# A change to a kernel

A Trainium2 kernel in raw Bass for eight cores. Each change is traced through the code before it is run; then its result is given, and at the end why.

## The inputs

From the reference program:

~~~python
kernel_name = 'mk_flamingo_gated_d2_seqx_r4_c56b54'
~~~

The reference program's inputs, by name, type and shape, before any split over the cores:

~~~text
x: float32 [16, 112, 256]
ctx_768: float32 [16, 375, 192]
mask_BxS2_bk0: bool [16, 375]
g_xattn: float32 [2]
g_ffn: float32 [2]
L0_xattn_ln_x_g: float32 [192]
L0_xattn_ln_x_b: float32 [192]
L0_xattn_ln_l_g: float32 [256]
L0_xattn_ln_l_b: float32 [256]
L0_xattn_qn_g: float32 [64]
L0_xattn_kn_g: float32 [64]
L0_xattn_Wq: float32 [256, 256]
L0_xattn_Wkv: float32 [512, 192]
L0_xattn_Wlkv: float32 [512, 256]
L0_xattn_Wo: float32 [256, 256]
L0_xattn_bo: float32 [256]
L0_ffn_gate_query: float32 [16, 256]
L0_ffn_log_temp: float32 []
L0_ffn_w1: float32 [16, 256, 1024]
L0_ffn_b1: float32 [16, 1024]
L0_ffn_w2: float32 [16, 1024, 256]
L0_ffn_b2: float32 [16, 256]
L1_xattn_Wq: float32 [256, 256]
L1_xattn_bq: float32 [256]
L1_xattn_Wk: float32 [192, 256]
L1_xattn_bk: float32 [256]
L1_xattn_Wv: float32 [192, 256]
L1_xattn_bv: float32 [256]
L1_xattn_Wo: float32 [256, 256]
L1_xattn_bo: float32 [256]
L1_ffn_attn_norm_w: float32 [256]
L1_ffn_ffn_norm_w: float32 [256]
L1_ffn_wq: float32 [256, 256]
L1_ffn_wk: float32 [256, 256]
L1_ffn_wv: float32 [256, 256]
L1_ffn_wo: float32 [256, 256]
L1_ffn_router_w: float32 [256, 8]
L1_ffn_w1: float32 [8, 256, 512]
L1_ffn_w3: float32 [8, 256, 512]
L1_ffn_w2: float32 [8, 512, 256]
L1_ffn_freqs_cis: float32 [512, 16]
~~~

## The kernel

This version passes the check below. Parts that the changes do not touch are left out, as marked.

~~~python
from contextlib import ExitStack
import concourse.bass as bass
from concourse import mybir
F32 = mybir.dt.float32
F16 = mybir.dt.float16
U8 = mybir.dt.uint8
ALU = mybir.AluOpType
ACT = mybir.ActivationFunctionType
AX = mybir.AxisListType
CORES = 8
B_ALL = 16
B = B_ALL // CORES
S, D = 112, 256
# ... lines 14 to 16 left out
DC = D // 128
# ... lines 18 to 20 left out
PAD = 32
HG = 128 // PAD
E0, F0, CAP = 16, 1024, 64
SINKHORN = 6
E1, F1, TOP = 8, 512, 2
W0 = D * F0 // 128
W1 = 2 * D
RING, PIECES, STAGES = 4, 2, 4
# ... lines 29 to 38 stand in the diff
NEG = -1e9
MASKED = 1e30
FAR = 2.0 ** 100
COLS, ROWS = {}, {}
for _name, _n in (("lnx_g", 2), ("lnx_b", 2), ("lnl_g", 2), ("lnl_b", 2),
# ... lines 44 to 57 left out
class Chain:
    def __init__(self, eng, sem, base=0):
        self.eng, self.sem, self.base, self.n = eng, sem, base, 0
    def __call__(self, instruction):
        self.n += 1
        instruction.then_inc(self.sem, 1)
        self.eng.wait_ge(self.sem, self.base + self.n)
class Core:
    def __init__(self, nc, inputs, out):
        self.nc, self.inp, self.out = nc, inputs, out
# ... lines 68 to 74 left out
        at = COLS[name][0] + c
        return self.cols[0:parts, at:at + n]
    def row(self, name, c=0, n=None, parts=S):
        at, width = ROWS[name]
        return self.rows[0:parts, at + c:at + c + (width - c if n is None else n)]
class Stage:
    def __init__(self, core, name):
        self.core, self.nc, self.name, self.stack = core, core.nc, name, ExitStack()
# ... lines 83 to 87 left out
    def sb(self, name, shape, dt=F32):
        return self.stack.enter_context(self.nc.sbuf_tensor(f"{self.name}_{name}", shape, dt))
    def bank(self, name, dt=F32, cols=512):
        return self.stack.enter_context(self.nc.psum_tensor(f"{self.name}_{name}", [128, cols], dt))
    def sem(self, name):
        self.core.spent.append(self.nc.alloc_semaphore(name=f"{self.name}_{name}"))
        return self.core.spent[-1]
def after(eng, sem, value):
    if not (isinstance(value, int) and value <= 0):
        eng.wait_ge(sem, value)
# ... lines 98 to 128 left out
def xa0_banks():
# ... lines 130 to 136 left out
    for n, event in enumerate(e for e in XA0_PE if e not in banks):
# ... lines 138 to 142 left out
def l0_xattn_stage(core):
    nc, inp = core.nc, core.inp
    def keep(name, shape, dt=F32):
        return core.stack.enter_context(nc.sbuf_tensor(name, shape, dt))
    core.stored = core.stack.enter_context(nc.semaphore("stored"))
    core.x = keep("x_tokens", [S, B, D])
    core.x_sums = keep("x_sums", [S, B, 6])
    core.ident = keep("ident", [128, 128])
    core.cols = keep("cols", [128, NCOLS])
    core.rows = keep("rows", [128, NROWS])
    core.half = keep("minus_half", [128, 64])
    core.identh = keep("ident_half", [128, 128], F16)
# ... lines 155 to 162 stand in the diff
    core.ctx = core.w0_stack.enter_context(nc.sbuf_tensor("ctx", [CP, B, CT, CD], F32))
    core.cT1 = core.w0_stack.enter_context(nc.sbuf_tensor("xa1_cT", [CF, B, 2, 2, C], F16))
    core.w1kv = core.w_staged[0:CF, STAGES - 1, 0:2 * W1].rearrange("p (c n) -> p c n", c=2)
    core.w1_hi, core.w1_lo = (core.w_first[0:CF, RING - 1, z, 0:2 * W1].rearrange("p (c n) -> p c n", c=2) for z in range(2))
    with Stage(core, "xa0") as st:
# ... lines 168 to 200 left out
        (x_in, rows_in, cols_in, ident_in, wkv_in, wl_in, wo_in, mask_in, gate_ready, half_ready, stats, var_ready,
# ... lines 202 to 205 left out
         hT_ready, wo_written, x_updated, gate_query_in, gates_in, gains_in) = (st.sem(n) for n in
# ... lines 207 to 213 left out
        core.first_in = [st.sem(f"first_in{n}") for n in range(STAGES)]
        core.second_in = [st.sem(f"second_in{n}") for n in range(RING)]
        core.high = {engine: st.sem(f"high_{engine}") for engine in ("act", "dve")}
        core.low = st.sem("low")
        core.w1_in, core.w1_hi_ready, core.w1_lo_ready, core.rT_written, core.rT_hi, core.rT_lo = (
            st.sem(n) for n in "w1_in w1_hi_ready w1_lo_ready rT_written rT_hi rT_lo".split())
        kT_ready = (kT_act, kT_dve)
        pT_ready = {"act": pT_act, "dve": pT_dve}
        at = xa0_at
# ... lines 223 to 239 left out
        with nc.Block() as block:
            @block.sync
            def _(sp):
# ... lines 243 to 246 left out
                sp.dma_start(core.ident[:], inp["ident"]).then_inc(ident_in, 16)
                sp.dma_start(wkv[:], inp["w0kv"].rearrange("(c p) n -> p c n", p=CF)).then_inc(wkv_in, 16)
                context(1)
                sp.dma_start(wl[:], inp["w0l"].rearrange("(c p) n -> p c n", p=128)).then_inc(wl_in, 16)
# ... lines 251 to 254 left out
                sp.dma_start(core.w1kv, inp["w1kv"].rearrange("(c p) n -> p c n", p=CF)).then_inc(core.w1_in, 16)
# ... lines 256 to 258 left out
                sp.dma_start(wo[:], inp["w0o"].rearrange("(c p) n -> p c n", p=128)).then_inc(wo_in, 16)
# ... lines 260 to 267 left out
            def _(pool):
# ... lines 269 to 281 left out
                pool.tensor_tensor(core.w1_lo, core.w1kv, core.w1_hi, ALU.subtract).then_inc(core.w1_lo_ready, 1)
# ... lines 283 to 285 left out
            def _(dve):
# ... lines 287 to 296 left out
                for what, b, j in XA0_DVE:
# ... lines 298 to 303 left out
                    if what == "cn":
                        dve.wait_ge(rstd_ready, 2 if b == 0 else 4)
                        for t in range(CT):
                            dve.tensor_scalar(cn[:, b, t, :], ctx[:, b, t, :], cmom[:, b, t, 0:1], crstd[:, b, t:t + 1],
                                              ALU.subtract, ALU.mult).then_inc(cn_ready, 1)
# ... lines 309 to 324 left out
                    if what == "xn":
# ... lines 326 to 330 left out
                        dve.tensor_scalar(xn[:, b, :], core.x[:, b, :], xmom[:, b, 0:1], xrstd[:, b:b + 1],
                                          ALU.subtract, ALU.mult).then_inc(xn_ready, 1)
# ... lines 333 to 415 left out
                    if what == "rT":
                        dve.wait_ge(core.rT_hi, at("rT", b, j))
                        dve.tensor_tensor(core.cT1[:, b, j, 1, :], bank_of("rT", b, j)[0:CF, 0:C], core.cT1[:, b, j, 0, :],
                                          ALU.subtract).then_inc(core.rT_lo, 1)
                    if what == "wo":
# ... lines 421 to 426 left out
                        dve.scalar_tensor_tensor(out=xn[:, b, :], in0=bank_of("wo", b, 0)[0:S, 0:D], scalar=core.gate[0:S, 0:1],
                                                 in1=bo[:], op0=ALU.mult, op1=ALU.add).then_inc(x_updated, 1)
                        dve.wait_ge(x_updated, 2 * at("wo", b) - 1)
                        dve.tensor_tensor(core.x[:, b, :], core.x[:, b, :], xn[:, b, :], ALU.add).then_inc(x_updated, 1)
                        dve.wait_ge(x_updated, 2 * at("wo", b))
                        dve.bn_stats(core.x_sums[:, b, :], core.x[:, b, :])
            @block.scalar
            def _(act):
                act.dma_start(core.x[:], inp["x"].rearrange("b s d -> s b d")).then_inc(x_in, 16)
                act.dma_start(core.rows[:, 0:4], inp["rows"][:, 0:4].broadcast_to([128, 4])).then_inc(gates_in, 16)
                act.dma_start(core.cols[:], inp["cols"]).then_inc(cols_in, 16)
# ... lines 438 to 442 left out
                for what, b, j in XA0_ACT:
                    if what == "split":
                        split_high(core, act, EARLY[j])
                    if what == "whigh":
                        act.wait_ge(core.w1_in, 16)
                        act.activation(core.w1_hi, core.w1kv, ACT.Copy).then_inc(core.w1_hi_ready, 1)
# ... lines 449 to 462 left out
                    if what == "kv":
                        act.wait_ge(kv_written, at("kv", b, j))
                        act.activation(kv[:, b, j, :], bank_of("kv", b, j)[0:CP, :], ACT.Copy).then_inc(kv_ready, 1)
# ... lines 466 to 618 left out
def load_second(core, sp, e, used=None):
# ... lines 620 to 623 left out
def wait_split(core, eng, e):
    eng.wait_ge(core.low, (e + 1) * PIECES)
def split_high(core, eng, j, used=None):
    e, p = divmod(j, PIECES)
    at = slice(p * W0 // PIECES, (p + 1) * W0 // PIECES)
# ... lines 629 to 634 left out
def split_low(core, eng, j):
    e, p = divmod(j, PIECES)
    at = slice(p * W0 // PIECES, (p + 1) * W0 // PIECES)
    eng.wait_ge(core.high[HIGH_BY[j]], HIGH_BY[:j + 1].count(HIGH_BY[j]))
    eng.tensor_tensor(core.w_first[:, e % RING, 1, at], core.w_staged[:, e % STAGES, at], core.w_first[:, e % RING, 0, at],
                      ALU.subtract).then_inc(core.low, 1)
# ... lines 641 to 652 left out
    def keep(name, shape, dt=F32):
        return core.xa1_stack.enter_context(core.nc.sbuf_tensor(name, shape, dt, side="right"))
    core.q1, core.q2 = (keep(n, [S, B, H1 // HG, HG * DIAGONAL], F16) for n in ("q1", "q2"))
    core.causal_heads, core.ident_scaled = (keep(n, [S, HG * S], F16) for n in ("causal_heads", "ident_scaled"))
class ContextPrep:
    def __init__(self, core, st, kept):
        nc = core.nc
        def keep(name, shape, dt=F32):
            return core.xa1_stack.enter_context(nc.sbuf_tensor(name, shape, dt, side="right"))
        self.core, self.inp = core, core.inp
        core.k1, core.k2 = (keep(n, [128, B, H1 // HG, C], F16) for n in ("k1", "k2"))
        core.v = keep("v", [CP, B, CT, H1, 2 * VW], F16)
        core.xa1_wq, core.xa1_wo = (keep(n, [128, DC, D]) for n in ("xa1_wq", "xa1_wo"))
        self.khi, self.klo = (kept(n, [128, B, DC, C], F16) for n in ("khi", "klo"))
        self.banks = [st.bank(f"front{n}") for n in range(FRONT_BANKS)]
        core.k_moved = st.sem("k_moved")
        (self.rest_in, self.k_written, self.k_hi, self.k_lo, self.k2_filled, self.v_written, self.v_hi, self.v_lo) = (
            st.sem(n) for n in "rest_in k_written k_hi k_lo k2_filled v_written v_hi v_lo".split())
# ... lines 671 to 674 left out
    def load(self, sp):
        for dst, src in ((self.core.xa1_wq, "w1q"), (self.core.xa1_wo, "w1o")):
            sp.dma_start(dst[:], self.inp[src].rearrange("(c p) n -> p c n", p=128)).then_inc(self.rest_in, 16)
    def terms(self):
        high, low = self.core.w1_hi, self.core.w1_lo
        return [(c, w, z) for c in range(2) for w, z in ((high, 0), (high, 1), (low, 0))]
    def place_keys(self, sp, i):
        first, second = slice(i * PAD, i * PAD + HD1), slice(i * PAD + HD1, (i + 1) * PAD)
# ... lines 683 to 686 left out
    def pe(self, pe, event, part=None):
# ... lines 688 to 692 left out
        bank, cT, terms = self.bank(event), self.core.cT1, self.terms()
# ... lines 694 to 716 left out
    def dve(self, dve, event):
        what, b, j = event
        n, bank = self.at(*event), self.bank(event)
        if what == "k":
            dve.wait_ge(self.k_hi, n)
            dve.scalar_tensor_tensor(out=self.klo[:, b, j, :], in0=bank[:, 0:C], scalar=self.core.col("bk", j),
                                     in1=self.khi[:, b, j, :], op0=ALU.add, op1=ALU.subtract).then_inc(self.k_lo, 1)
        if what == "v":
            dve.wait_ge(self.v_hi, n)
            dve.tensor_tensor(self.core.v[:, b, j, :, VW:VW + HD1], bank[0:CP, 0:D].rearrange("p (h d) -> p h d", d=HD1),
                              self.core.v[:, b, j, :, 0:HD1], ALU.subtract).then_inc(self.v_lo, 1)
def routing_stage(core, keep):
    nc, inp = core.nc, core.inp
    BE = B * E0
    core.norm_hi = keep("norm_hi", [S, B, D], F16)
    core.norm_lo = keep("norm_lo", [S, B, D], F16)
    core.place = keep("place", [S, BE])
    core.gates = keep("gates", [S, BE])
    core.b1 = keep("b1", [128, E0, F0 // 128])
    core.b2 = keep("b2", [128, E0, D])
    with Stage(core, "route") as st:
        core.biases_in = st.sem("biases_in")
# ... lines 739 to 761 left out
        (dve_step, normed, hi_ready, xT_written, xT_act, xT_dve, logits_written, d_ready, e_ready, s_ready, l_ready, t_ready,
         tT_written, um_ready, kernelT_ready, kernel_written, kernel_ready, u_ready, v_ready, vp_written, up_written,
         scaled_ready, affT_written, order_ready, place_written, tscale, var_ready, rstd_ready) = (
            st.sem(n) for n in "dve_step normed hi_ready xT_written xT_act xT_dve logits_written d_ready e_ready s_ready l_ready "
# ... lines 766 to 769 left out
        with nc.Block() as block:
            @block.sync
            def _(sp):
                prep.load(sp)
                sp.dma_start(core.b1[:].rearrange("p e f -> p (e f)"), inp["b1"]).then_inc(core.biases_in, 16)
# ... lines 775 to 788 left out
            def _(dve):
# ... lines 790 to 796 left out
                for b in range(B):
                    dve.tensor_scalar(xn[:, b, :], core.x[:, b, :], moments[:, b, 0:1], rstd[:, b:b + 1],
                                      ALU.subtract, ALU.mult).then_inc(normed, 1)
                dve.wait_ge(xT_written, B)
                dve.tensor_copy(xT[:, 1, :], xTb[1]).then_inc(xT_dve, 1)
                dve.tensor_copy(core.norm_hi[:], xn[:]).then_inc(hi_ready, 1)
                prep.dve(dve, ("k", 0, 0))
                dve.wait_ge(hi_ready, 1)
                dve.tensor_tensor(core.norm_lo[:], xn[:], core.norm_hi[:], ALU.subtract)
                dve.wait_ge(logits_written, 1)
                first = by_batch(logits[0:S, 0:BE])
                step(dve.tensor_reduce(m[:], first, AX.X, ALU.max))
                dve.tensor_tensor(by_batch(d[:]), first, widen(m[:], 2, E0), ALU.subtract).then_inc(d_ready, 1)
# ... lines 810 to 812 left out
                dve.scalar_tensor_tensor(out=by_batch(t[:]), in0=by_batch(d[:]), scalar=invt[:], in1=widen(ln[:], 2, E0),
                                         op0=ALU.mult, op1=ALU.subtract).then_inc(t_ready, 1)
# ... lines 815 to 852 left out
            def _(act):
# ... lines 854 to 856 left out
                act.activation(xT[:, 0, :], xTb[0], ACT.Copy).then_inc(xT_act, 1)
# ... lines 858 to 868 left out
                act.activation(kernel[:], kernelb, ACT.Copy).then_inc(kernel_ready, 1)
# ... lines 870 to 916 left out
def experts0_stage(core, keep):
    nc = core.nc
    FC = F0 // 128
# ... lines 920 to 923 left out
    with Stage(core, "ex0") as st:
# ... lines 925 to 931 left out
        y = st.sb("y", [SLOTS, 2, 2, D], F16)
# ... lines 933 to 935 left out
        yb = st.bank("yb")
        sc = [st.bank(f"sc{b}") for b in range(B)]
        pickTb = [bank[:].bitcast(F16) for bank in sc]
        (const, pick_ready, gat_written, xT_ready, gates_written, slot_gate_ready, pickT_written, pickT_ready,
         hid_written, h_ready, y_written, yf_ready, yhi_ready, ylo_ready, sc_written, x_updated, causal_in) = (st.sem(n) for n in
            "const pick_ready gat_written xT_ready gates_written slot_gate_ready pickT_written pickT_ready "
            "hid_written h_ready y_written yf_ready yhi_ready ylo_ready sc_written x_updated causal_in".split())
        three = ((0, 0), (0, 1), (1, 0))
        with nc.Block() as block:
            @block.sync
            def _(sp):
                for e in range(RING, E0):
                    if e - RING + LOADED_EARLY < E0:
                        load_first(core, sp, e - RING + LOADED_EARLY)
                    load_second(core, sp, e, y_written)
# ... lines 951 to 958 stand in the diff
            def _(pool):
                for j in range(EARLY.stop, E0 * PIECES):
                    split_low(core, pool, j)
                    if j in ARRAYS_AFTER:
# ... lines 963 to 969 left out
            def _(dve):
                place = core.place[:].rearrange("p (b e) -> p e b", e=E0)
                for first, last in ((0, 1), (1, E0)):
                    n = last - first
                    dve.tensor_tensor(pick[:, first:last, :, :],
                                      core.row("iota").unsqueeze(1).unsqueeze(1).broadcast_to([S, n, B, CAP]),
                                      widen(place[:, first:last, :], 3, CAP), ALU.is_equal).then_inc(pick_ready, 1)
# ... lines 977 to 979 left out
                dve.tensor_tensor(gates16[:, :, 1:2], gates, gates16[:, :, 0:1], ALU.subtract).then_inc(const, 1)
                def outputs(e):
                    dve.wait_ge(y_written, e + 1)
                    dve.tensor_tensor(yf[:, e % 2, :], yb[0:SLOTS, 0:D], core.b2[:, e, :], ALU.add).then_inc(yf_ready, 1)
# ... lines 984 to 1006 left out
                for b in range(B):
                    dve.wait_ge(sc_written, E0)
                    dve.tensor_tensor(core.x[:, b, :], core.x[:, b, :], sc[b][0:S, 0:D], ALU.add).then_inc(x_updated, 1)
                for b in range(B):
                    dve.wait_ge(x_updated, b + 1)
                    dve.bn_stats(core.x_sums[:, b, :], core.x[:, b, :])
            @block.scalar
            def _(act):
# ... lines 1015 to 1024 left out
                for i in range(E0 + 1):
                    if i < E0:
                        for f in range(FC):
                            act.wait_ge(hid_written, FC * i + HALF_F * (f // HALF_F + 1))
# ... lines 1029 to 1046 left out
            def _(pe):
# ... lines 1048 to 1057 left out
                def hidden(e):
# ... lines 1059 to 1061 left out
                    for f in range(FC):
# ... lines 1063 to 1066 left out
                        terms = [(c, a, z) for c in range(DC) for a, z in three]
# ... lines 1068 to 1071 left out
                def outputs(e):
                    pe.wait_ge(core.second_in[e % RING], 16 * (e // RING + 1))
                    pe.wait_ge(h_ready, FC * (e + 1))
# ... lines 1075 to 1080 left out
                    last.then_inc(y_written, 1)
# ... lines 1082 to 1092 left out
                for i in range(E0 + 2):
# ... lines 1094 to 1097 left out
                    if i == 0:
                        pe.wait_ge(const, 2)
                        pe.wait_ge(pick_ready, 2)
                        for e in range(E0):
                            for b in range(B):
                                last = pe.matmul(yb[b * CAP:(b + 1) * CAP, 2 * e:2 * e + 2], pick[:, e, b, :],
# ... lines 1104 to 1110 left out
                            last.then_inc(pickT_written, 1)
                    if 1 <= i <= E0:
                        outputs(i - 1)
                    if i >= 2:
# ... lines 1115 to 1138 stand in the diff
def attention_order():
    fill = {(0, 0): [("cq", 1, 0)], (2, 3): [("cnorm", 0, 0)], (4, 3): [("cnorm", 0, 1)],
            (5, 0): [("chT", 0, 0), ("chT", 0, 1)], (5, 1): [("cwo", 0, 0), ("cwo", 0, 1)], (5, 2): [("sln", 0, 0), ("turns", 0, 0)],
            (6, 1): [("sxr", 0, 0)], (6, 3): [("sx", 0, 0), ("cnorm", 1, 0)], (7, 1): [("sqk", 0, 0), ("sv", 0, 0)],
            (7, 3): [("sturn", 0, 0), ("chT", 1, 0)], (8, 2): [("shalf", 0, 0)],
            (8, 3): [("sq1T", 0, 0), ("skT", 0, 0), ("cnorm", 1, 1), ("chT", 1, 1), ("cwo", 1, 0), ("cwo", 1, 1)]}
# ... lines 1145 to 1147 left out
    order = [("cx", 0, 0), ("cx", 1, 0), ("cq", 0, 0), ("cq1T", 0, 0)] + of(0, "cmax", HG, 0) + of(0, "cmax", HG, 1)
    order += [("cq1T", 0, 1)] + of(0, "cmax", HG, 2) + of(0, "cmax", HG, 3) + of(1, "cmax", HG, 0) + [("cq2T", 0, 0)]
    order += of(1, "cmax", HG, 1) + [("cq1T", 0, 2)] + of(1, "cmax", HG, 2) + of(1, "cmax", HG, 3)
    for g in range(len(groups) + 1):
        order += of(g - 1, "clow", CT, 2) + of(g, "cst", CT, 0) + of(g + 2, "cmax", HG, 0) + of(g + 1, "cq2T")
        order += fill.get((g, 0), []) + of(g, "cst", CT, 1) + of(g, "chigh", CT, 0) + of(g + 2, "cmax", HG, 1)
        order += fill.get((g, 1), []) + of(g, "clow", CT, 0) + of(g, "cst", CT, 2) + of(g, "chigh", CT, 1)
        order += of(g - 1, "cpv", HG, 0) + of(g + 2, "cmax", HG, 2) + of(g, "clow", CT, 1) + of(g - 1, "cpv", HG, 1)
        order += fill.get((g, 2), []) + of(g, "chigh", CT, 2) + of(g + 2, "cmax", HG, 3) + of(g - 1, "cpv", HG, 2)
        order += of(g + 3, "cq1T") + of(g - 1, "cpv", HG, 3) + fill.get((g, 3), [])
    order += [("sln", 1, 0), ("smax", 0, 0), ("sq1T", 0, 1), ("sxr", 1, 0), ("skT", 0, 1), ("sx", 1, 0), ("smax", 0, 1),
              ("sq2T", 0, 0), ("sq1T", 0, 2), ("sqk", 1, 0), ("sst", 0, 0), ("smax", 0, 2), ("sq2T", 0, 1), ("sv", 1, 0),
              ("sturn", 1, 0), ("sst", 0, 1), ("sq2T", 0, 2), ("shalf", 1, 0), ("sq1T", 0, 3), ("smax", 0, 3), ("spv", 0, 0),
              ("sq1T", 1, 0), ("skT", 1, 0), ("sst", 0, 2), ("sq2T", 0, 3), ("smax", 1, 0), ("skT", 1, 1), ("spv", 0, 1),
              ("sq2T", 1, 0), ("sq1T", 1, 1), ("sst", 0, 3), ("smax", 1, 1), ("spv", 0, 2), ("sst", 1, 0), ("sq2T", 1, 1),
              ("sq1T", 1, 2), ("smax", 1, 2), ("spv", 0, 3), ("sst", 1, 1), ("sout", 0, 0), ("sq2T", 1, 2), ("sq1T", 1, 3),
              ("smax", 1, 3), ("shT", 0, 0), ("sst", 1, 2), ("spv", 1, 0), ("swo", 0, 0), ("swo", 0, 1), ("sq2T", 1, 3),
              ("sst", 1, 3), ("spv", 1, 1), ("shn", 0, 0), ("spv", 1, 2), ("srouter", 0, 0), ("spv", 1, 3), ("sout", 1, 0),
# ... lines 1166 to 1168 left out
ATTENTION_BANKS = {"cst": "score", "sx": "score", "skT": "score", "sst": "score", "cmax": "top", "sqk": "top", "smax": "top",
                   "cpv": "out", "spv": "out"}
ATTENTION_BANKS.update({what: "mix" for what in ("cx", "cq", "cq1T", "cq2T", "chT", "cwo", "sq1T", "sq2T", "sv", "shT", "swo",
                                                 "shn", "srouter")})
BANK_COUNT = {"score": 2, "top": 2, "out": 1, "mix": 3}
def bank_event(what, b, j):
    if what in ("cwo", "swo"):
        return what, b, 0
    if what == "cpv":
        return what, b, j - j % (H1 // 2)
    if what == "spv":
# ... lines 1180 to 1189 stand in the diff
    NC = H1 // HG
    W = HG * S
    wq, wo, k1, k2, v = core.xa1_wq, core.xa1_wo, core.k1, core.k2, core.v
    q1, q2, causal_heads, ident_scaled = core.q1, core.q2, core.causal_heads, core.ident_scaled
    core.base = keep("base", [S, B, D])
    core.hT = keep("hT", [128, 2, DC, B * S], F16)
    core.logits = keep("logits", [S, B, E1])
    with Stage(core, "at") as st:
        s_wqk, s_wv = st.sb("s_wqk", [128, DC, 2 * D]), st.sb("s_wv", [128, DC, D])
        s_wo, router = st.sb("s_wo", [128, DC, D]), st.sb("router", [128, DC, E1])
        freqs, cosr, sinr = (st.sb(n, [S, HD1]) for n in ("freqs", "cosr", "sinr"))
        kk, sv = st.sb("kk", [S, B, 2, H1 * PAD], F16), st.sb("sv", [S, B, H1, VW])
# ... lines 1202 to 1208 left out
        q1T, q2T = (st.sb(n, [128, 4, W], F16) for n in ("q1T", "q2T"))
# ... lines 1210 to 1223 left out
        (weights_in, freqs_in, zeroed, ones_made, sums_ready, stats, var_ready, rstd_ready, const, normed, xT_written, xT_ready,
         q_written, q_step, q_ready, q1T_written, q1T_ready, max_written, m_ready, q2T_written, q2T_ready, st_written,
         probs_ready, ph_ready, pl_dve, pl_pool, pv_written, norm_step, heads_ready, hT_written, hT_ready, wo_written,
         x_updated) = (st.sem(n) for n in
# ... lines 1228 to 1231 left out
        (s_stats, s_var, s_power, turns_ready, n_ready, xr_ready, sxT_written, sxT_ready, qk_written, rot_step, rot_ready, sq1_ready,
# ... lines 1233 to 1235 left out
         hn_written, hTf_ready, hi_ready, router_written, router_read) = (st.sem(n) for n in
# ... lines 1237 to 1241 left out
        def at(what, b, j=0):
# ... lines 1243 to 1260 left out
        def low(eng, b, j):
            c, t = divmod(j, CT)
            g = NC * b + c
            eng.wait_ge(ph_ready, CT * g + t + 1)
            after(eng, pv_written, HG * (g - 1))
            eng.tensor_tensor(pl[:, g % 2, t, :], pT[:, t, :], ph[:, g % 2, t, :], ALU.subtract)\
               .then_inc(lows_made(g, t)[0], 1)
        def low_by(b, j):
            return CLOW_BY[NC * b + j // CT, j % CT]
        with nc.Block() as block:
            @block.sync
            def _(sp):
# ... lines 1273 to 1279 stand in the diff
                pool.wait_ge(var_ready, 1)
                pool.tensor_tensor(rstd[:], ve[:], core.half[0:S, 0:B], ALU.pow).then_inc(rstd_ready, 1)
                pool.wait_ge(zeroed, 1)
                pool.wait_ge(q_ready, 1)
# ... lines 1284 to 1286 left out
                lows = iter(j for j in M_PIECES["at"] if M_LOW_BY[j] == "pool")
                for what, b, j in ATTENTION:
                    if what == "clow" and low_by(b, j) == "pool":
                        low(pool, b, j)
# ... lines 1291 to 1299 left out
            def _(dve):
# ... lines 1301 to 1308 left out
                for what, b, j in ATTENTION:
                    if what == "cx":
                        dve.wait_ge(rstd_ready, 1)
                        dve.tensor_scalar(xn[:, b, :], core.x[:, b, :], moments[:, b, 0:1], rstd[:, b:b + 1],
                                          ALU.subtract, ALU.mult).then_inc(normed, 1)
                    if what == "cq":
# ... lines 1315 to 1323 left out
                        dve.tensor_tensor(diagonal(q2, b)[:, :, 0:HD1], by_head(qf[:, b, :]), diagonal(q1, b)[:, :, 0:HD1],
                                          ALU.subtract).then_inc(q_ready, 1)
                    if what == "cq1T":
# ... lines 1327 to 1329 left out
                        dve.tensor_copy(q1T[:, n % 4, :], bank_of("cq1T", b, j)[:].bitcast(F16)[:, 0:W]).then_inc(q1T_ready, 1)
                    if what == "cq2T":
# ... lines 1332 to 1334 left out
                        dve.tensor_copy(q2T[:, n % 4, :], bank_of("cq2T", b, j)[:].bitcast(F16)[:, 0:W]).then_inc(q2T_ready, 1)
# ... lines 1336 to 1356 left out
                    if what == "cwo" and j == DC - 1:
                        n = at("cwo", b, j)
                        dve.wait_ge(wo_written, n)
                        dve.scalar_tensor_tensor(out=add[:, b, :], in0=bank_of("cwo", b)[0:S, 0:D], scalar=core.gate[0:S, 1:2],
                                                 in1=bo[:], op0=ALU.mult, op1=ALU.add).then_inc(x_updated, 1)
                        dve.wait_ge(x_updated, n - 1)
                        dve.tensor_tensor(core.x[:, b, :], core.x[:, b, :], add[:, b, :], ALU.add).then_inc(x_updated, 1)
                        dve.wait_ge(x_updated, n)
# ... lines 1365 to 1379 left out
                    if what == "sxr":
                        dve.wait_ge(s_power, b + 1)
                        dve.tensor_scalar(xn[:, b, :], core.x[:, b, :], smoments[:, b, 0:1], spower[:, b, 1:2],
                                          ALU.subtract, ALU.mult).then_inc(xr_ready, 1)
                        dve.tensor_scalar(core.base[:, b, :], core.x[:, b, :], smoments[:, b, 0:1], spower[:, b, 0:1],
                                          ALU.subtract, ALU.mult).then_inc(n_ready, 1)
# ... lines 1386 to 1399 left out
                    if what == "shalf":
                        n = at("shalf", b)
                        dve.wait_ge(khi_ready, n)
                        dve.tensor_tensor(k_places(b, 0)[:, :, HD1:PAD], qk[:, b, 1, :, :], k_places(b, 0)[:, :, 0:HD1],
                                          ALU.subtract).then_inc(sk1_ready, 1)
                        dve.wait_ge(sq1_ready, n)
                        dve.wait_ge(q2T_written, at("cq2T", b, NC - 1))
                        dve.tensor_tensor(diagonal(q2, b)[:, :, 0:HD1], qk[:, b, 0, :, :], diagonal(q1, b)[:, :, 0:HD1],
                                          ALU.subtract).then_inc(sq2_ready, 1)
                    if what == "sq1T":
# ... lines 1410 to 1413 left out
                        dve.tensor_copy(q1T[:, n % 4, :], bank_of("sq1T", b, j)[:].bitcast(F16)[:, 0:W]).then_inc(sq1T_ready, 1)
                    if what == "smax":
                        dve.wait_ge(smax_written, at("smax", b, j))
# ... lines 1417 to 1443 left out
                    if what == "srouter":
# ... lines 1445 to 1447 left out
                        dve.tensor_copy(hi, hTf[:, b, :, :]).then_inc(hi_ready, 1)
                        dve.wait_ge(hi_ready, n)
                        dve.tensor_tensor(lo, hTf[:, b, :, :], hi, ALU.subtract)
                        dve.wait_ge(router_written, n)
                        dve.tensor_copy(core.logits[:, b, :], bank_of("srouter", b)[0:S, 0:E1]).then_inc(router_read, 1)
# ... lines 1453 to 1455 left out
            def _(act):
                act.preload_act_table_set("natural_log_exp_and_others")
                highs = iter(M_PIECES["at"])
                for what, b, j in ATTENTION:
                    if what == "cx":
                        act.wait_ge(xT_written, at("cx", b))
# ... lines 1462 to 1467 left out
                    if what == "cst":
# ... lines 1469 to 1472 left out
                        act.activation(pT[:, t, :], bank_of("cst", b, j)[0:CP, 0:W], ACT.Exp).then_inc(probs_ready, 1)
                    if what == "chigh":
# ... lines 1475 to 1477 left out
                        act.activation(ph[:, g % 2, t, :], pT[:, t, :], ACT.Copy).then_inc(ph_ready, 1)
                    if what == "chT":
                        act.wait_ge(hT_written, at("chT", b, j))
                        act.activation(headsT[:, b, j, :], bank_of("chT", b, j)[:, 0:S], ACT.Copy).then_inc(hT_ready, 1)
# ... lines 1482 to 1486 left out
                    if what == "shalf":
# ... lines 1488 to 1490 left out
                        act.activation(k_places(b, 0)[:, :, 0:HD1], qk[:, b, 1, :, :], ACT.Copy).then_inc(khi_ready, 1)
                        act.activation(diagonal(q1, b).rearrange("p h (two d) -> p h two d", two=2),
                                       widen(qk[:, b, 0, :, :], 2, 2), ACT.Copy).then_inc(sq1_ready, 1)
                        act.activation(k_places(b, 1)[:, :, 0:HD1], qk[:, b, 1, :, :], ACT.Copy).then_inc(sk2_ready, 1)
                    if what == "sv":
                        act.wait_ge(v_written, at("sv", b))
                        act.activation(sv[:, b, :, 0:HD1], by_head(bank_of("sv", b)[0:S, 0:D]), ACT.Copy).then_inc(v_ready, 1)
                    if what == "skT":
                        act.wait_ge(kT_written, at("skT", b, j))
                        act.activation(kT[:, b, j, :, :].rearrange("p c s -> p (c s)"),
                                       bank_of("skT", b, j)[:].bitcast(F16)[:, 0:NC * S], ACT.Copy).then_inc(kT_ready, 1)
# ... lines 1502 to 1526 left out
            def _(pe):
# ... lines 1528 to 1533 left out
                def wait_read(what, b, j):
                    if what == "cpv":
                        pe.wait_ge(norm_step, 4 * at("cnorm", b, 2 * j // H1) - 1)
                    elif what == "spv":
                        pe.wait_ge(sheads_ready, at("sout", b))
                    elif what == "cwo":
                        pe.wait_ge(x_updated, at("cwo", b, DC - 1) - 1)
# ... lines 1541 to 1544 left out
                for what, b, j in ATTENTION:
# ... lines 1546 to 1550 left out
                    if what == "cx":
                        pe.wait_ge(normed, at("cx", b))
# ... lines 1553 to 1555 left out
                    if what == "cq":
                        pe.wait_ge(xT_ready, at("cx", b))
# ... lines 1558 to 1615 left out
                    if what in ("sq1T", "sq2T"):
                        pe.wait_ge(sq1_ready, at("shalf", b))
                        if what == "sq2T":
                            pe.wait_ge(sq2_ready, at("shalf", b))
                            pe.wait_ge(sm_ready, at("smax", b, j))
# ... lines 1621 to 1623 left out
                        last.then_inc((sq1T_written, sq2T_written)[what == "sq2T"], 1)
# ... lines 1625 to 1650 left out
                    if what == "shT":
                        pe.wait_ge(sheads_ready, at("sout", b))
# ... lines 1653 to 1664 left out
                    if what == "srouter":
                        pe.wait_ge(hTf_ready, DC * at("shn", b))
                        for c in range(DC):
                            last = pe.matmul(bank[0:S, 0:E1], hTf[:, b, c, :], router[:, c, :], start=(c == 0),
                                             stop=(c == DC - 1))
                        last.then_inc(router_written, 1)
def experts1_stage(core, keep):
    nc = core.nc
    FC = F1 // 128
    W = B * S
    place_mixture(core, keep, E1)
    with Stage(core, "ex1") as st:
        combine = st.sb("combine", [S, B, E1])
# ... lines 1678 to 1696 stand in the diff
                sp.wait_ge(core.stored, 16 * B)
            @block.vector
            def _(dve):
                step = Chain(dve, dve_step)
                def best(n):
                    step(dve.tensor_reduce(mx[:], l2[:], AX.X, ALU.max))
                    step(dve.tensor_tensor(eq[:], l2[:], widen(mx[:], 2, E1), ALU.is_equal))
# ... lines 1704 to 1713 left out
                def shares():
                    step(dve.tensor_tensor(combine[:], combine[:], sel[:], ALU.mult))
                    step(dve.tensor_reduce(tot[:], combine[:], AX.X, ALU.add))
                    step(dve.reciprocal(tot[:], tot[:]))
                    step(dve.tensor_scalar(tot[:], tot[:], core.gate[0:S, 3:4], None, ALU.mult))
                    step(dve.tensor_tensor(combine[:], combine[:], widen(tot[:], 2, E1), ALU.mult))
# ... lines 1720 to 1734 stand in the diff
                        after(dve, x_updated, B * (e - 1) + b + 1)
                        dve.scalar_tensor_tensor(out=core.x[:, b, :], in0=yb[(B * e + b) % 4][0:S, 0:D],
                                                 scalar=combine[:, b, e:e + 1], in1=core.x[:, b, :],
                                                 op0=ALU.mult, op1=ALU.add).then_inc(x_updated, 1)
                step(dve.tensor_reduce(mx[:], core.logits[:], AX.X, ALU.max))
                dve.tensor_tensor(l2[:], core.logits[:], widen(mx[:], 2, E1), ALU.subtract).then_inc(diff_ready, 1)
                step(dve.memset(sel[:], 0.0))
                step(dve.memset(ones[:], 1.0))
                dve.wait_ge(diff_ready, 1)
# ... lines 1744 to 1757 stand in the diff
                        update(e - 1)
                update(E1 - 1)
            @block.scalar
            def _(act):
                def silu(i):
# ... lines 1763 to 1790 stand in the diff
                        for m, banks, ready, written in ((0, ub, g_ready, u_written), (1, zb, p_ready, z_written)):
                            after(pe, ready, i - 1)
                            for q, (c, a, z) in enumerate(terms):
                                last = pe.matmul(banks[i % 2][:, 0:W],
                                                 core.m_split[e][:, a, m, c * F1 + f * 128:c * F1 + (f + 1) * 128],
# ... lines 1796 to 1810 stand in the diff
                        hidden(e)
                    if e >= 1:
                        outputs(e - 1)
def build(nc, inputs, out):
    core = Core(nc, inputs, out)
    with core.stack:
# ... lines 1817 to 1819 left out
                def keep(name, shape, dt=F32):
                    return kept.enter_context(nc.sbuf_tensor(name, shape, dt))
                routing_stage(core, keep)
                place_diagonals(core)
                experts0_stage(core, keep)
        core.clear_semaphores()
        with ExitStack() as kept:
            def keep(name, shape, dt=F32):
# ... lines 1828 to 1835 stand in the diff
            core.clear_semaphores()
            experts1_stage(core, keep)
            core.clear_semaphores()
def kernel(**inputs):
# ... lines 1840 to 1876 left out
    for core in range(CORES):
# ... lines 1878 to 1902 left out
~~~

## The check

Each version is built for the chip and then run in the instruction-level simulator with its race detector on. The run must end, and the outputs must be finite and agree with the reference within bounds. A version can fail by a data race, a semaphore race, a deadlock, NaN or inf, wrong values, a read of memory that it has not written, or a refusal by the build. The simulator fills memory that was never written with NaN and refuses most reads of bytes that still belong to an earlier tile.

## Change 1, to the kernel above

~~~diff
--- before.py
+++ after.py
@@ -29,10 +29,10 @@
 HIGH_BY = ["dve" if e >= 1 and p == 1 else "act" for e in range(E0) for p in range(PIECES)]
 EARLY = range(0, PIECES)
 LOADED_EARLY = STAGES + EARLY.stop // PIECES
-M_STAGED = 2
-M_LOADS = {"ex0": (0, M_STAGED), "at": (M_STAGED, 5), "ex1": (5, E1)}
-M_PIECES = {"at": range(0, 3 * 4), "ex1": range(3 * 4, 3 * E1)}
-M_LOW_BY = ["pool" if j < 6 else "dve" for j in range(3 * E1)]
+M_STAGED = 3
+M_KEPT = 4
+M_PIECES = {"at": range(0, 2 * M_KEPT), "ex1": range(2 * M_KEPT, 2 * E1)}
+M_LOW_BY = ["pool" if j < 6 else "dve" for j in range(2 * E1)]
 LN_EPS = 1e-5
 RMS_EPS = 1e-6
 RMS_MIN_SQ = 1e-16
@@ -155,8 +155,7 @@
     core.gate_query = keep("gate_query", [128, DC, E0])
     core.gate = keep("gate_tanh", [128, 4])
     core.w_staged = keep("w_staged", [128, STAGES, W0])
-    core.m_staged = core.w_staged[:, 0:STAGES - 1, :].rearrange("p s w -> p (s w)")\
-        .rearrange("p (e n f) -> p e n f", e=M_STAGED, n=3)
+    core.m_staged = core.w_staged[:, 0:M_STAGED, :].rearrange("p e (n f) -> p e n f", n=2)
     core.m_in = [core.stack.enter_context(nc.semaphore(f"m_in{n}")) for n in range(M_STAGED)]
     core.w_first = core.w0_stack.enter_context(nc.sbuf_tensor("w0_first", [128, RING, 2, W0], F16))
     core.w_second = core.w0_stack.enter_context(nc.sbuf_tensor("w0_second", [128, RING, W0], F32))
@@ -951,8 +950,8 @@
                     if e - RING < HG:
                         core.prep.place_keys(sp, e - RING)
                 sp.dma_start(causal[:], core.inp["causal"]).then_inc(causal_in, 16)
-                for e in range(*M_LOADS["ex0"]):
-                    wait_split(core, sp, E0 - STAGES + e + 1)
+                for e in range(M_STAGED):
+                    wait_split(core, sp, E0 - STAGES + e)
                     load_mixture(core, sp, e, e + 1)
                 sp.wait_ge(core.k_moved, 16 * HG * 2 * 3)
             @block.gpsimd
@@ -1115,24 +1114,29 @@
                         scatter(i - 2)
 def place_mixture(core, keep, last):
     for e in range(len(core.m_split), last):
-        core.m_split.append(keep(f"m_split{e}", [128, 2, 3, 2 * F1], F16))
+        core.m_split.append(keep(f"m_split{e}", [128, 2, 2, 2 * F1], F16))
+        core.m_last.append(keep(f"m_last{e}", [128, 2 * F1]))
 def load_mixture(core, sp, first, last):
     for e in range(first, last):
         if e >= M_STAGED:
-            wait_low(core, sp, 3 * (e - M_STAGED + 1))
-        for n, name in enumerate(("m_w1", "m_w3", "m_w2")):
-            sp.dma_start(core.m_staged[:, e % M_STAGED, n, :].rearrange("p (c f) -> p c f", f=F1 if name != "m_w2" else D),
+            wait_low(core, sp, 2 * (e - M_STAGED + 1))
+        for n, name in enumerate(("m_w1", "m_w3")):
+            sp.dma_start(core.m_staged[:, e % M_STAGED, n, :].rearrange("p (c f) -> p c f", f=F1),
                          core.inp[name][e, :, :].rearrange("(c p) f -> p c f", p=128))\
               .then_inc(core.m_in[e % M_STAGED], 16)
+def load_last(core, sp, first, last):
+    for e in range(first, last):
+        sp.dma_start(core.m_last[e][:].rearrange("p (c f) -> p c f", f=D),
+                     core.inp["m_w2"][e, :, :].rearrange("(c p) f -> p c f", p=128)).then_inc(core.m_last_in, 16)
 def mixture_high(core, eng, j):
-    e, n = divmod(j, 3)
-    eng.wait_ge(core.m_in[e % M_STAGED], 48 * (e // M_STAGED + 1))
+    e, n = divmod(j, 2)
+    eng.wait_ge(core.m_in[e % M_STAGED], 32 * (e // M_STAGED + 1))
     eng.activation(core.m_split[e][:, 0, n, :], core.m_staged[:, e % M_STAGED, n, :], ACT.Copy).then_inc(core.m_high, 1)
 def wait_low(core, eng, n):
     for by in ("pool", "dve"):
         after(eng, core.m_low[by], M_LOW_BY[:n].count(by))
 def mixture_low(core, eng, j):
-    e, n = divmod(j, 3)
+    e, n = divmod(j, 2)
     eng.wait_ge(core.m_high, j + 1)
     eng.tensor_tensor(core.m_split[e][:, 1, n, :], core.m_staged[:, e % M_STAGED, n, :], core.m_split[e][:, 0, n, :],
                       ALU.subtract).then_inc(core.m_low[M_LOW_BY[j]], 1)
@@ -1180,10 +1184,9 @@
         return what, b, 0
     return what, b, j
 BANK_ORDER = {n: [e for e in ATTENTION if ATTENTION_BANKS.get(e[0]) == n and bank_event(*e) == e] for n in BANK_COUNT}
-M_HIGHS_AFTER = {("cx", 1, 0): 5, ("chigh", 0, 5): 1, ("chigh", 0, 11): 1, ("sq2T", 0, 1): 1, ("sq2T", 0, 3): 1,
-                 ("sq2T", 1, 0): 1, ("sq2T", 1, 2): 1, ("sst", 1, 3): 1}
+M_HIGHS_AFTER = {("cx", 1, 0): 4, ("chigh", 0, 5): 1, ("chigh", 0, 11): 1, ("sq2T", 0, 1): 1, ("sq2T", 1, 1): 1}
 M_LOWS_AFTER = {"pool": {("cq1T", 0, 0): 4, ("clow", 0, 4): 1, ("clow", 0, 10): 1},
-                "dve": {("sq1T", 0, 3): 2, ("smax", 1, 3): 2, ("sout", 1, 0): 2}}
+                "dve": {("sq1T", 0, 3): 1, ("smax", 1, 3): 1}}
 CLOW_BY = {(g, t): "dve" if t == CT - 1 and g in (1, 3, 7) else "pool" for g in range(B * H1 // HG) for t in range(CT)}
 def l1_attention_stage(core, keep):
     nc, inp = core.nc, core.inp
@@ -1273,7 +1276,8 @@
                 sp.dma_start(freqs[:], inp["freqs"][0:S, :]).then_inc(freqs_in, 16)
                 for dst, src in ((s_wqk, "s_wqk"), (s_wv, "s_wv"), (s_wo, "s_wo"), (router, "router")):
                     sp.dma_start(dst[:], inp[src].rearrange("(c p) n -> p c n", p=128)).then_inc(weights_in, 16)
-                load_mixture(core, sp, *M_LOADS["at"])
+                load_last(core, sp, 0, M_KEPT)
+                load_mixture(core, sp, M_STAGED, M_KEPT + M_STAGED)
                 sp.wait_ge(weights_in, 16 * 4)
             @block.gpsimd
             def _(pool):
@@ -1678,19 +1682,19 @@
         l2, eq, run, sel, ones = (st.sb(n, [S, B, E1]) for n in ("l2", "eq", "run", "sel", "ones"))
         mx, tot = st.sb("mx", [S, B]), st.sb("tot", [S, B])
         g = st.sb("g", [128, 2, W])
-        p = st.sb("p", [128, 2, W])
-        split = st.sb("split", [128, 2, 2, FC, W], F16)
+        p = st.sb("p", [128, 2, FC, W])
         ub = [st.bank("u0"), st.bank("u1")]
         zb = [st.bank("z0"), st.bank("z1")]
         yb = [st.bank(f"y{n}") for n in range(4)]
-        (u_written, z_written, g_ready, p_ready, hi_ready, lo_ready, y_written, x_updated, dve_step,
+        (u_written, z_written, g_ready, p_ready, y_written, x_updated, dve_step,
          exp_ready, diff_ready) = (st.sem(n) for n in
-            "u_written z_written g_ready p_ready hi_ready lo_ready y_written x_updated dve_step "
+            "u_written z_written g_ready p_ready y_written x_updated dve_step "
             "exp_ready diff_ready".split())
         with nc.Block() as block:
             @block.sync
             def _(sp):
-                load_mixture(core, sp, *M_LOADS["ex1"])
+                load_mixture(core, sp, M_KEPT + M_STAGED, E1)
+                load_last(core, sp, M_KEPT, E1)
                 for b in range(B):
                     sp.wait_ge(x_updated, B * (E1 - 1) + b + 1)
                     sp.dma_start(core.out[b, :, :], core.x[:, b, :]).then_inc(core.stored, 16)
@@ -1720,15 +1724,11 @@
                     step(dve.scalar_tensor_tensor(out=core.x[:], in0=core.base[:], scalar=core.gate[0:S, 3:4],
                                                   in1=core.x[:], op0=ALU.mult, op1=ALU.add))
                 def product(i):
+                    e, f = divmod(i, FC)
                     dve.wait_ge(z_written, i + 1)
                     dve.wait_ge(g_ready, i + 1)
-                    after(dve, lo_ready, i - 1)
-                    dve.tensor_tensor(p[:, i % 2, :], zb[i % 2][:, 0:W], g[:, i % 2, :], ALU.mult).then_inc(p_ready, 1)
-                def low(i):
-                    e, f = divmod(i, FC)
-                    dve.wait_ge(hi_ready, i + 1)
-                    dve.tensor_tensor(split[:, e % 2, 1, f, :], p[:, i % 2, :], split[:, e % 2, 0, f, :], ALU.subtract)\
-                       .then_inc(lo_ready, 1)
+                    after(dve, y_written, B * (e - 1))
+                    dve.tensor_tensor(p[:, e % 2, f, :], zb[i % 2][:, 0:W], g[:, i % 2, :], ALU.mult).then_inc(p_ready, 1)
                 def update(e):
                     for b in range(B):
                         dve.wait_ge(y_written, B * e + b + 1)
@@ -1744,14 +1744,10 @@
                 for e in range(E1):
                     for i in range(FC * e, FC * (e + 1)):
                         product(i)
-                        if i >= 1:
-                            low(i - 1)
                         if e == 0 and i % FC < TOP:
                             best(i % FC)
                     if e == 0:
                         shares()
-                    if e == E1 - 1:
-                        low(FC * E1 - 1)
                     if e >= 1:
                         for j in M_PIECES["ex1"][2 * (e - 1):2 * e]:
                             mixture_low(core, dve, j)
@@ -1763,28 +1759,20 @@
                     act.wait_ge(u_written, i + 1)
                     after(act, p_ready, i - 1)
                     act.activation(g[:, i % 2, :], ub[i % 2][:, 0:W], ACT.Silu).then_inc(g_ready, 1)
-                def high(i):
-                    e, f = divmod(i, FC)
-                    act.wait_ge(p_ready, i + 1)
-                    after(act, y_written, B * (e - 1))
-                    act.activation(split[:, e % 2, 0, f, :], p[:, i % 2, :], ACT.Copy).then_inc(hi_ready, 1)
                 act.wait_ge(diff_ready, 1)
                 act.activation(combine[:], l2[:], ACT.Exp).then_inc(exp_ready, 1)
                 highs = iter(M_PIECES["ex1"])
                 for i in range(FC * E1):
                     silu(i)
-                    if i >= 1:
-                        high(i - 1)
                     if i % 2:
                         for j in highs:
                             mixture_high(core, act, j)
                             break
-                high(FC * E1 - 1)
             @block.tensor
             def _(pe):
                 three = ((0, 0), (0, 1), (1, 0))
                 def hidden(e):
-                    wait_low(core, pe, 3 * e + 2)
+                    wait_low(core, pe, 2 * e + 2)
                     for f in range(FC):
                         i = FC * e + f
                         terms = [(c, a, z) for c in range(DC) for a, z in three]
@@ -1796,15 +1784,13 @@
                                                  core.hT[:, z, c, :], start=(q == 0), stop=(q == len(terms) - 1))
                             last.then_inc(written, 1)
                 def outputs(e):
-                    wait_low(core, pe, 3 * e + 3)
-                    pe.wait_ge(lo_ready, FC * (e + 1))
-                    terms = [(f, a, z) for f in range(FC) for a, z in three]
+                    pe.wait_ge(core.m_last_in, 16 * (M_KEPT if e < M_KEPT else E1))
+                    pe.wait_ge(p_ready, FC * (e + 1))
                     for b in range(B):
                         after(pe, x_updated, B * (e - 2) + b + 1)
-                        for q, (f, a, z) in enumerate(terms):
-                            last = pe.matmul(yb[(B * e + b) % 4][0:S, 0:D], split[:, e % 2, a, f, b * S:(b + 1) * S],
-                                             core.m_split[e][:, z, 2, f * D:(f + 1) * D], start=(q == 0),
-                                             stop=(q == len(terms) - 1))
+                        for f in range(FC):
+                            last = pe.matmul(yb[(B * e + b) % 4][0:S, 0:D], p[:, e % 2, f, b * S:(b + 1) * S],
+                                             core.m_last[e][:, f * D:(f + 1) * D], start=(f == 0), stop=(f == FC - 1))
                         last.then_inc(y_written, 1)
                 for e in range(E1 + 1):
                     if e < E1:
@@ -1828,8 +1814,8 @@
                 return kept.enter_context(nc.sbuf_tensor(name, shape, dt))
             def signal(name):
                 return kept.enter_context(nc.semaphore(name))
-            core.m_split = []
-            place_mixture(core, keep, M_PIECES["at"].stop // 3)
+            core.m_split, core.m_last, core.m_last_in = [], [], signal("m_last_in")
+            place_mixture(core, keep, M_KEPT)
             core.m_high, core.m_low = signal("m_high"), {by: signal(f"m_low_{by}") for by in ("pool", "dve")}
             with core.xa1_stack:
                 l1_attention_stage(core, keep)
~~~

### Trace

1. The diff, in order.
 - Constants: `M_STAGED` 2 to 3, `M_KEPT = 4`, two pieces per expert, `M_PIECES` at 0..7 and ex1 8..15, `M_LOW_BY` pool for j below 6, else dve.
 - `m_staged`: slots 0..2 of `w_staged`, one per expert, viewed as [128, 3, 2, 1024].
 - ex0 sync queue: three staged loads, `wait_split` on 12, 13, 14.
 - `place_mixture`: `m_split` shrinks to [128, 2, 2, 1024] F16; fp32 `m_last` [128, 1024] added.
 - `load_mixture`: two DMAs per expert. `load_last`: one, on the single semaphore `m_last_in`. `mixture_high` and `mixture_low`: `divmod(j, 2)`, threshold 32.
 - Attention schedule: 8 highs, 6 pool lows, 2 dve lows.
 - Attention sync queue: `load_last` 0..3, `load_mixture` 3..6.
 - ex1: `p` becomes [128, 2, 4, 224] fp32; `split`, `hi_ready`, `lo_ready`, `high` and `low` removed; sync loads mixture 7 and last 4..7; the output matmul is fp32.
 - build: `m_last`, `m_last_in`, `place_mixture` to 4.

2. Staging shape. `W0` = 256*1024/128 = 2048 and 2*F1 = 1024, so one slot holds n=2 pieces exactly. Slot 3, which held `w1kv`, is outside the view. Does the load overwrite live expert weights? Slot e last held expert 12+e. `wait_split(core, sp, E0 - STAGES + e)` waits for `low` at 26, 28, 30. Each low waits for its high through `HIGH_BY[:j+1].count`, so both readers of that slot are done. Closed.

3. Staging semaphores. Expert e uses `m_in[e % 3]` at 32*(e//3+1). Expert 3's DMAs follow `wait_low(2)`, and the lows of pieces 0 and 1 followed the wait at 32. Expert 6 follows `wait_low(8)`: pool 6, dve 2. Expert 7 uses `m_in[1]`, needs 96, and its load follows `wait_low(10)`: pool 6, dve 4. Every reload therefore follows the full count of the previous load on its semaphore. Closed.

4. Attention highs and lows. Highs are 4+1+1+1+1 = 8; pool lows 4+1+1 = 6; dve lows 1+1 = 2. All match `M_PIECES["at"]`. Can the pool block a producer it waits for? After `clow(0,4)` it needs `m_high` 5, given after `chigh(0,5)`. That chigh needs the exponent for t=2; the earlier reader of that `pT` slice, `clow(0,2)`, precedes on pool. After `clow(0,10)` it needs high 6, after `chigh(0,11)`; the matching earlier reader `clow(0,8)` also precedes on pool. The group-2 low terms that feed pv precede too. High 7 needs expert 3, loaded after pool lows 0 and 1. The dve low at `sq1T(0,3)` follows `sq2T(0,1)` in the order, and the one at `smax(1,3)` follows `sq2T(1,1)`. No cycle appears in the printed lines.

5. Space. One expert costs 12 KiB before; now 8 KiB of `m_split` plus 4 KiB of `m_last`. Four are kept in either version. In ex1, `p` grows from 1792 to 7168 bytes but `split`, 7168 bytes, goes. Growth is not positive; no sum is needed.

6. New operands. The product reads one PSUM tensor (`zb`) and one SBUF tensor (`g`), writing fp32 SBUF. The matmul takes fp32 `p` [128, 112] as stationary and fp32 `m_last` [128, 256] as moving, into 256 fp32 columns of one bank; four f trips accumulate with start only at f=0. The retained router matmul also uses fp32 operands. Legal. The names `m_last` and `m_last_in` are set before `place_mixture` and either load.

7. ex1 flow without `high` and `low`. Writing slot e%2 of `p` waits `after(dve, y_written, B * (e - 1))`: e=0 and 1 need nothing, e=2 needs 2 (outputs(0) done), e=7 needs 12 (outputs(5) done). PE's `p_ready >= 4*(e+1)` covers every f. The PE order is hidden(0), hidden(1), outputs(0), hidden(2), and so on; product of e=2 comes after outputs(0). ACT high 8 is at i=1, high 9 at i=3, and the last, 15, at i=15. DVE trip 1 makes lows 8 and 9; trip 4 makes 14 and 15. Expert 4's hidden needs dve 4, reached on trip 1. No deadlock.

8. `m_last_in`. Four DMAs in attention each give 16, total 64; no printed wait on it there. ex1 later issues four more, to 128. PE waits:
`pe.wait_ge(core.m_last_in, 16 * (M_KEPT if e < M_KEPT else E1))`, which is 64 for e=0..3 and 128 for e=4..7. Can increments of the second batch meet the wait at 64 meant for the first?

9. What orders the second batch? `load_mixture(core, sp, M_KEPT + M_STAGED, E1)` first waits `wait_low(10)`, meaning dve lows 8 and 9. These occur in DVE trip e=1, after product(7) and before `update(0)`. Product(7) needs hidden(1), which PE issues before outputs(0). No edge runs from PE's wait for 64 to SP's second `load_last`. At the end of attention, SP waits only for `weights_in`, not `m_last_in`. `m_last_in` is a kept signal rather than a `Stage.sem` entry, and the four increments are meant to survive into ex1.

10. Does an earlier queue position help? The Trainium skill's DMA page says completion is not FIFO per issuing engine, and that with DMAs in flight sharing one semaphore, early engine completions of a later one may fill the count of an earlier one. It asks for one semaphore per in-flight slot. Here, for example, expert 0's DMA could still miss an engine while expert 4's DMA brings the sum to 64. PE would then read incomplete `m_last[0]`. Later `m_in` waits concern other DMAs and do not prove these landed. A Block end is not a proof either: the code itself waits explicitly for DMAs it needs finished there.

11. The wait at 128 needs all eight full DMAs and is sound. The waits at 64 for outputs(0) to outputs(3) are the exposed ones. Actual timing would probably have the first batch landed long before, with the right values, but the race detector judges by order: increments from the second batch are unordered with the wait at 64.

12. Forecast: the staging, counts, shapes and accumulation hold. The fault is `m_last_in` shared by two batches with an intermediate threshold, expected as a semaphore race rather than as wrong values. The underlying data hazard on `m_last` comes through the same wait and ranks behind it. The remaining doubt is whether an unseen barrier or the detector treats the first batch as complete.

Verdict before the run: it fails with a semaphore race (chance of passing: 14 in 100).

### Result

The version passed the check.

## Why change 1 passed

A near version failed with a data race:

~~~text
RaceCondition: Single-core race (core 0)
READ(w_staged) without proper synchronization with prior op WRITE(w_staged) which is DVE instruction #358, but this READ is only synchronized with DVE instructions through #356.
Prior Instruction I-3553 : DVE TensorTensor wait:S[at_turns_ready]>=3 out=[dt.float32@w_staged_set+6656:[[8192, 112], [1, 512]]] in=[dt.float32@at_top1_set:[[512, 112], [1, 512]], dt.float32@at_cosr_set:[[16, 112], [0, 32], [1, 16]]] op=AluOpType.mult  update:S[at_rot_step]++1
[cut]
~~~

From that version to this one:

~~~diff
--- before.py
+++ after.py
@@ -30,5 +30,5 @@
 EARLY = range(0, PIECES)
 LOADED_EARLY = STAGES + EARLY.stop // PIECES
-M_STAGED = 4
+M_STAGED = 3
 M_KEPT = 4
 M_PIECES = {"at": range(0, 2 * M_KEPT), "ex1": range(2 * M_KEPT, 2 * E1)}
@@ -156,5 +156,5 @@
     core.gate = keep("gate_tanh", [128, 4])
     core.w_staged = keep("w_staged", [128, STAGES, W0])
-    core.m_staged = core.w_staged[:].rearrange("p e (n f) -> p e n f", n=2)
+    core.m_staged = core.w_staged[:, 0:M_STAGED, :].rearrange("p e (n f) -> p e n f", n=2)
     core.m_in = [core.stack.enter_context(nc.semaphore(f"m_in{n}")) for n in range(M_STAGED)]
     core.w_first = core.w0_stack.enter_context(nc.sbuf_tensor("w0_first", [128, RING, 2, W0], F16))
@@ -1278,5 +1278,5 @@
                     sp.dma_start(dst[:], inp[src].rearrange("(c p) n -> p c n", p=128)).then_inc(weights_in, 16)
                 load_last(core, sp, 0, M_KEPT)
-                load_mixture(core, sp, M_STAGED, E1)
+                load_mixture(core, sp, M_STAGED, M_KEPT + M_STAGED)
                 sp.wait_ge(weights_in, 16 * 4)
             @block.gpsimd
@@ -1694,4 +1694,5 @@
             @block.sync
             def _(sp):
+                load_mixture(core, sp, M_KEPT + M_STAGED, E1)
                 load_last(core, sp, M_KEPT, E1)
                 for b in range(B):
~~~

The place where it could most easily have broken is the fourth staging slot. `w_staged` has rows of 4 × 2048 = 8192 floats, so slot 3 covers 6144 to 8191. The near version had `M_STAGED = 4` and viewed all of `w_staged`, so an expert's first staged piece lay at 6144 to 7167. The message shows a DVE `TensorTensor` with a `cosr` input, likely the rotary step, writing 512 floats at 6656, inside that piece. A read of `w_staged` was ordered with DVE only through #356, not #358. The cut message does not name the reader; a mixture high or low on that piece is likely.

`core.w_staged[:, 0:M_STAGED, :]` with `M_STAGED = 3` ends at 6143. The kernel before the change stopped there too, through `0:STAGES - 1`. With three slots, expert 7 must wait for lows 8 and 9, which only ex1 makes. Its load therefore stands in ex1, while attention stops at `M_KEPT + M_STAGED`.

The deciding rule is the detector's, from the message: conflicting accesses to the same bytes need an ordering. Here the mixture's slots and that scratch no longer share bytes.

The trace in hindsight. Steps 10 and 11 went wrong, and with them step 12's forecast of a semaphore race. What step 9 states is true, but it stopped at the dve lows and did not follow them back to `m_in`. Step 10 said "Later `m_in` waits concern other DMAs and do not prove these landed." The code has a chain. The second `load_last` follows `wait_low(10)`; low 8 waits for high 8, which waits for `m_in[1]` at 64, the full load of expert 4. That load was issued on the same SP queue after the first `load_last`, and both have 128 as slowest dimension, hence 16 engines. The Trainium skill's DMA page says a semaphore increment is a strongly ordered write, landing after every earlier write from its engine. So the first 64 counts precede the second batch. The page's warning about a later DMA on fewer engines does not apply. Whether the detector uses this argument is not shown; its pass settles nothing about a chip.

Step 2 excluded slot 3 only as the old home of `w1kv` and never asked what else uses it in attention. The tenant's lines are left out. The counts in steps 3 to 5 recount correctly.

To carry over. When a staging view over a reused buffer is resized, check which bytes other phases use as scratch. Before calling two DMA batches on one semaphore unordered, follow what the second batch waits for to later full-count DMAs on the same queue and the same engines.
